# A change to a kernel

A Trainium2 kernel in Tile. Each change is traced through the code before it is run; then its result is given, and at the end why.

## The inputs

From the reference program:

~~~python
kernel_name = 'mk_xattn_seq_d2_seqx_r4_242e9b'
~~~

The reference program's inputs, by name, type and shape:

~~~text
x: float32 [2, 1024, 256]
ctx_1024: float32 [2, 64, 256]
mask_BxS2_ik0: int32 [2, 64]
L0_xattn_sa_ln_g: float32 [256]
L0_xattn_sa_ln_b: float32 [256]
L0_xattn_sa_in_w: float32 [768, 256]
L0_xattn_sa_in_b: float32 [768]
L0_xattn_sa_out_w: float32 [256, 256]
L0_xattn_sa_out_b: float32 [256]
L0_xattn_ca_q_ln_g: float32 [256]
L0_xattn_ca_q_ln_b: float32 [256]
L0_xattn_ca_kv_ln_g: float32 [256]
L0_xattn_ca_kv_ln_b: float32 [256]
L0_xattn_ca_in_w: float32 [768, 256]
L0_xattn_ca_in_b: float32 [768]
L0_xattn_ca_out_w: float32 [256, 256]
L0_xattn_ca_out_b: float32 [256]
L0_xattn_moe_ln_g: float32 [256]
L0_xattn_moe_ln_b: float32 [256]
L0_xattn_router_w: float32 [8, 256]
L0_xattn_router_b: float32 [8]
L0_xattn_e_fc1_w: float32 [8, 1024, 256]
L0_xattn_e_fc1_b: float32 [8, 1024]
L0_xattn_e_fc2_w: float32 [8, 256, 1024]
L0_xattn_e_fc2_b: float32 [8, 256]
L1_xattn_ln0_w: float32 [256]
L1_xattn_ln0_b: float32 [256]
L1_xattn_qkv_w: float32 [768, 256]
L1_xattn_sa_proj_w: float32 [256, 256]
L1_xattn_ln1_w: float32 [256]
L1_xattn_ln1_b: float32 [256]
L1_xattn_q_w: float32 [256, 256]
L1_xattn_k_w: float32 [256, 256]
L1_xattn_v_w: float32 [256, 256]
L1_xattn_ca_proj_w: float32 [256, 256]
L1_xattn_ln2_w: float32 [256]
L1_xattn_ln2_b: float32 [256]
L1_xattn_fc1_w: float32 [1024, 256]
L1_xattn_fc1_b: float32 [1024]
L1_xattn_fc2_w: float32 [256, 1024]
L1_xattn_fc2_b: float32 [256]
~~~

## The kernel

This version passes the check below. Parts that the changes do not touch are left out, as marked.

~~~python
import math
from contextlib import ExitStack
import concourse.bass as bass
import concourse.tile as tile
from concourse import mybir
from concourse.masks import make_identity
from concourse._compat import with_exitstack
F32 = mybir.dt.float32
F32R = mybir.dt.float32r
I32 = mybir.dt.int32
U32 = mybir.dt.uint32
AF = mybir.ActivationFunctionType
ALU = mybir.AluOpType
AX = mybir.AxisListType
PSUM = bass.MemoryType.PSUM
ENG = mybir.EngineType
P = 128
B, S, D, H, DH = 2, 1024, 256, 16, 16
SK = 64
E, DFF = 8, 1024
NT = B * S // P
TB = S // P
SCALE = 0.25
EPS = 1e-5
GUESS = 0x5F3759DF
LEAD = 10
CELL = 3.3
RATE = (1.05, 1.0)
VW = 18
NK = 5
# ... lines 31 to 38 stand in the diff
WIDE = D + 4
LNS = ["sa", "cq", "ckv", "moe", "ln0", "ln1", "ln2"]
C_LN = {n: 4 * i for i, n in enumerate(LNS)}
C_Q = [28 + 8 * i for i in range(4)]
C_K = [32 + 8 * i for i in range(4)]
C_LOW = 136
C_IOTA = 60
C_BASE = 68
C_TOK = 76
C_FILL = 92
C_SLOT = 100
C_TILE = 123
C_RB = 131
# ... lines 52 to 58 stand in the diff
W_O, W_V, W_Q, W_K = 0, 512, 1024, 1536
NSELF = 2048
X_Q, NCROSS = 512, 1024
X_K, X_V, NCTX = 0, 512, 1024
W_B1, W_1, W_2, W_B2 = 0, 8, 2056, 4104
NFF = 4360
class Task:
    def __init__(self, steps, cost, first=-99, last=None, mark=None, after=(), rank=0, light=False):
        self.steps, self.left, self.first, self.light = steps, cost, first, light
        self.soft, self.last = last is None, 9999 if last is None else last
        self.mark, self.after, self.rank = mark, after, rank
class Stream:
    def __init__(self, rate):
        self.tasks, self.made, self.rate = [], set(), rate
    def add(self, steps, cost, **k):
        self.tasks.append(Task(steps, cost, **k))
    def advance(self, t, cell=0):
        cost, wait = next(t.steps, None), None
# ... lines 77 to 80 left out
        if cost is None:
            self.tasks.remove(t)
            self.made.add(t.mark)
        elif cost <= 0.0:
            t.first = max(t.first, cell + max(1, math.ceil(-cost / CELL)))
        else:
            t.left -= cost
            if wait is not None:
                t.first = max(t.first, cell + max(1, math.ceil(wait / CELL)))
            if done:
                self.tasks.remove(t)
                self.made.add(t.mark)
        return cost
    def steady(self, cell, most):
        spent = 0.0
        for t in sorted((t for t in self.tasks if t.light), key=lambda t: -t.rank):
            if spent < most and t.first <= cell and self.made.issuperset(t.after):
# ... lines 98 to 111 left out
        most, cost = self.rate, 0.0
# ... lines 113 to 122 left out
        assert mark in self.made, mark
    def rest(self, later, cell, mark=None):
        now, ready = 0.0, {t: (t.first - cell) * CELL for t in self.tasks}
        while (self.tasks or later) and (mark is None or mark not in self.made):
# ... lines 127 to 158 left out
):
    nc = tc.nc
    const = ctx.enter_context(tc.tile_pool(name="const", bufs=1))
    wpool = ctx.enter_context(tc.tile_pool(name="wpool", bufs=1))
    small = ctx.enter_context(tc.tile_pool(name="small", bufs=2))
# ... lines 164 to 168 left out
    free = list(range(8))
# ... lines 170 to 175 left out
    cols = const.tile([P, NCOL], F32, name="cols")
    def load_x(t, n):
        nc.sync.dma_start(out=x_sb[:, t : t + n, :], in_=x_view[:, t : t + n, :])
    weights = {}
    def load_attention(i):
        of, n, tag = (cross_w, NCROSS, "wc") if i % 2 else (self_w, NSELF, "ws")
        weights[i] = wpool.tile([P, n], F32, tag=tag, name=f"w_att{i}")
# ... lines 183 to 206 left out
    ones = const.tile([P, P], F32, name="ones")
# ... lines 208 to 240 left out
        for _ in range(3):
# ... lines 242 to 257 left out
    def center(src, pair, held, tag, pool=small):
# ... lines 259 to 267 left out
    def turned(xns):
        i, tp = bank()
        tp = tp.rearrange("p (k n) -> p k n", k=2)
# ... lines 271 to 274 left out
    def affine(dst, i, tp, ln):
        c = C_LN[ln]
        for k in range(2):
            nc.scalar.activation(
                dst[:, k, :], tp[:, k, :], AF.Identity,
                bias=cols[:, c + 2 + k : c + 3 + k], scale=cols[:, c + k : c + k + 1],
            )
        free.append(i)
    def norm_task(first, nt, ln, dst, tag, pool=small, held=None, engine=None):
# ... lines 284 to 289 left out
        for t0 in range(0, nt, 2):
# ... lines 291 to 293 left out
            i, tp = turned(xns)
            affine(dst[:, :, t0 * P : (t0 + 2) * P], i, tp, ln)
            yield 1.0, 1.8
    def norm_pairs(first, nt, ln, dst, tag, arrive):
# ... lines 298 to 310 left out
        for n in range(nt // 2):
# ... lines 312 to 315 left out
            i, tp = turned(center(src, (2 * n, 2 * n + 1), (mv, rs), tag))
# ... lines 317 to 387 left out
    def self_attention(layer, tail, heads, arrive, extra, when_ready, beside=None):
# ... lines 389 to 392 left out
        def results_pool():
            side = {"side": "right"} if layer else {}
            return tail.enter_context(tc.tile_pool(name=f"opool{layer}", bufs=2, **side))
        def weights_pool():
            return pools.enter_context(tc.tile_pool(name=f"qpool{layer}", bufs=1, side="right"))
        if layer == 0:
            opool = results_pool()
        vpool = (tail if layer else pools).enter_context(
            tc.tile_pool(name=f"vpool{layer}", bufs=2)
# ... lines 402 to 407 left out
        stage, turn, beginning = [mixture.spare], [0, 1], ExitStack()
# ... lines 409 to 418 left out
        xT, V, ot, sums, acc = {}, {}, {}, {}, {}
# ... lines 420 to 424 left out
        def x_turned(b):
            xT[b] = vpool.tile([P, 2, S], F32, tag="xT", name=f"xT_{names}{b}", bufs=1)
            return xT[b]
        held = []
# ... lines 429 to 474 left out
        def project_heads(b, pair, blk, at, bias, to):
# ... lines 476 to 488 left out
            hi, lo = parts[:, 0], parts[:, 1]
# ... lines 490 to 503 left out
        def keys(b, pair):
            parts = k_parts[4 * layer + 2 * b + pair]
            for blk in range(2):
                to = parts[:, :, 512 * blk : 512 * (blk + 1)]
                yield from project_heads(b, pair, blk, W_K, C_K[att], to)
            yield -2.5
            for g in range(2):
                k = 4 * b + 2 * pair + g
                def load(k=k, g=g):
                    nc.sync.dma_start(
                        out=KS[k % NK].bitcast(F32),
                        in_=parts[:, 64 * g : 64 * (g + 1)].rearrange("l p s -> p l s"),
                    )
                when_free(8 * (k + 4 - NK) + 8 if k >= NK else -99, load)
        def queries(b, qh, pair):
# ... lines 519 to 522 left out
            for g in range(2):
                def load(g=g):
                    for part in range(2):
                        rows = parts[part, 64 * g : 64 * (g + 1)]
                        nc.sync.dma_start(
                            out=QS[2 * pair + g][part].bitcast(F32),
                            in_=rows.unsqueeze(1).to_broadcast([64, 2, 512]),
                        )
                when_free(8 * (h + g - 3) if h >= 4 else -99, load)
        def twice():
            t = staged(1).rearrange("p (n d) -> p n d", d=P)
            for g in range(2):
                for n, at in enumerate((W_Q, W_K)):
                    for k in range(2):
                        lo = at + k * D + 64 * g
# ... lines 538 to 542 left out
        def first_group(g, ws):
# ... lines 544 to 558 left out
            hi, whole = [staged(0)[:, 512 * n : 512 * (n + 1)] for n in range(2)]
            bias = cols[:, C_TWICE + 4 + 2 * layer + g : C_TWICE + 5 + 2 * layer + g]
# ... lines 561 to 574 left out
        def add_heads(b, qh, pair):
            h = 8 * b + 4 * qh + 2 * pair
            last = 8 * h - LEAD - 8
# ... lines 578 to 596 left out
        def finish(h, cell):
# ... lines 598 to 600 left out
            if layer == 0 and h >= 8 * B - 2:
                if g == 3:
                    stream.add(
                        side_by_side([acc.pop(h - 1), acc.pop(h)], ot[b, qh][:, 1, :]), 2.0,
                        mark="compact", rank=80,
# ... lines 606 to 614 left out
            if g % 2 == 1:
                by = opool.tile([P, 512], F32, tag="by", name=f"by_{names}{h}", bufs=1)
# ... lines 617 to 621 left out
                late = 3 + 2 * slow
# ... lines 623 to 659 left out
        def project(b, qh, after=()):
# ... lines 661 to 667 left out
        def score(kind, cell, j):
# ... lines 669 to 672 left out
            if kind == "a":
# ... lines 674 to 676 left out
                to = mx[h][:, qc, j, kh : kh + 1]
# ... lines 678 to 692 left out
        def scores(lanes):
# ... lines 694 to 696 left out
            while any(lanes):
                done = []
                for lane, now in zip(lanes, at):
# ... lines 700 to 707 left out
                    last = now[0] == len(products)
# ... lines 709 to 718 left out
                if wave == 3 or not any(lanes):
                    half = len(emptied) // 2
# ... lines 721 to 730 left out
        def collect(h):
            at = reduced[0] if reduced[0] in free else free[-1]
            top = banks[:, at, :16].rearrange("p (c j) -> p c j", c=4)
            hi, lo = [spread[h % 2][:, :, n::32] for n in range(2)]
            both = mx.pop(h)
# ... lines 736 to 770 left out
        def begin():
# ... lines 772 to 903 left out
    def context_task(layer, w, c, pool):
# ... lines 905 to 909 left out
        if layer == 0:
# ... lines 911 to 913 left out
            i, tp = turned(xns)
            affine(kv, i, tp, "ckv")
        else:
            i, tp = turned([src(t) for t in range(B)])
# ... lines 918 to 933 left out
        for u in range(2):
            for g in range(2):
                bias = C_K[att] + 2 * u + g
# ... lines 937 to 954 left out
        for u in range(2):
            half = slice(SK * u, SK * (u + 1))
# ... lines 957 to 963 left out
    def cross_tasks(stream, layer, n, pool, first):
# ... lines 965 to 968 left out
        held = {}
        def norm():
            xT = held["xT"] = pool.tile([P, 2, 512], F32, tag="cx", name=f"xT_{name}")
# ... lines 972 to 974 left out
        before = [(m, n - 1) for m in ("cross", "asked")] if n > 0 else ["context"]
        stream.add(norm(), 2.0, mark=("cnorm", n), after=before[1:], first=first,
            rank=67 if layer == 0 else 40, light=True)
# ... lines 978 to 981 left out
        stream.add(
            weigh(layer, b, pool, w, name, held), 13.5,
            mark=("weighed", n), after=[("asked", n)], rank=30, light=True,
# ... lines 985 to 989 left out
    def ask(layer, pool, w, name, held):
        att = 2 * layer + 1
        yield -1.4
        xT = held["xT"]
# ... lines 994 to 1009 left out
    def weigh(layer, b, pool, w, name, held):
        kbd, vbd = kbds[layer], vbds[layer]
        q = held["ot"]
        shape = [P, 4 * 2, SK]
        less, pts, whole_scores = {}, {}, set()
        whole = maxima[0]
        def scores(g, n):
            got = [(r, *bank()) for r in (2 * n, 2 * n + 1)]
            masked = layer == 1 and not maxima[0]
            for t in range(4):
# ... lines 1020 to 1028 left out
                for r, _, p in got:
                    rows = slice(32 * r, 32 * r + 32)
# ... lines 1031 to 1045 left out
        def subtract(sc, src, engine, tag):
# ... lines 1047 to 1053 left out
        def mask(g, r):
            if (g, r) in whole_scores:
                sc = less[g, r].rearrange("p (c k) -> p c k", k=SK)
                row = mask_f[:, b * SK : (b + 1) * SK].unsqueeze(1).to_broadcast(shape)
# ... lines 1058 to 1132 left out
        held.update(division=None if whole else division)
# ... lines 1134 to 1140 left out
        if whole:
# ... lines 1142 to 1156 left out
            for now in cells:
                for step, *args in now:
                    step(*args)
                us = sum(costs.get(step, 0.0) for step, *_ in now)
                if us and now is cells[-1]:
# ... lines 1162 to 1164 left out
                elif now is not cells[-1]:
# ... lines 1166 to 1184 left out
    def share(w, name, first, held):
        if held["division"]:
            yield -2.6
            held["division"](1)
            yield 0.55
        yield -1.2
        for t0 in range(0, 4, 2):
            for cost in project_task(held["ot"], w, first + t0, t0, 2):
# ... lines 1193 to 1199 stand in the diff
    def fill(t, n):
        half = t[:, 4 * (n % 2) : 4 * (n % 2) + 4, :]
        if n < 2:
            nc.gpsimd.memset(half[:, :, :], 0.0)
            nc.gpsimd.memset(half[:, :, D + M_E0], -1.0)
            nc.gpsimd.tensor_scalar(
                half[:, :, D + M_TOK], cols[:, C_FILL : C_FILL + 4], 512.0 * n, None, ALU.add
            )
        nc.sync.dma_start(
            out=sorted_rows[512 * n : 512 * n + 512, :].rearrange("(p n) c -> p (n c)", n=4),
            in_=half.rearrange("p n c -> p (n c)"),
        )
    def dispatch_task(unit, pool, counted):
# ... lines 1213 to 1215 left out
        mv, rs = yield from statistics(src, 4, name)
        xd = pool.tile([P, 4, WIDE], F32, tag="dx", name=f"xd_{name}")
        for t in range(4):
            if t == 2 and maxima[0]:
                yield 0.0
            helper().tensor_scalar(
                xd[:, t, :D], src(t), mv[:, t, 0:1], rs[:, t : t + 1], ALU.subtract, ALU.mult
            )
        lg = small.tile([P, 4, E], F32, tag="lg", name=f"lg_{name}")
        yield -5.0 if maxima[0] else -1.8
        hT = pool.tile([P, 2, 512], F32, tag="dh", name=f"hT_{name}")
        for t0 in range(0, 4, 2):
            i, tp = turned([xd[:, t0 + n, :D] for n in range(2)])
            affine(hT[:, :, t0 * P : (t0 + 2) * P], i, tp, "moe")
# ... lines 1230 to 1237 left out
        nc.scalar.activation(lT[:E, :], pl[:E, :], AF.Identity, bias=cols[:E, C_RB : C_RB + 1])
# ... lines 1239 to 1249 left out
        shape = [P, 4, E]
# ... lines 1251 to 1253 left out
        for k in range(2):
# ... lines 1255 to 1258 left out
            first = small.tile([P, 4], F32, tag="first", name=f"first_{name}{k}")
# ... lines 1260 to 1267 left out
        h0, h1 = [h.rearrange("p t e -> p e t") for h in hots]
        chosen = small.tile([P, E, 4], F32, tag="chosen", name=f"chosen_{name}")
        upto = small.tile([P, E, 4], F32, tag="upto", name=f"upto_{name}")
        before = small.tile([P, E, 4], F32, tag="before", name=f"before_{name}")
# ... lines 1272 to 1309 left out
        nc.vector.tensor_tensor(xd[:, :, D + M_G1], ga[:, 1, :], ga[:, 0, :], ALU.mult)
        nc.vector.tensor_copy(xd[:, :, D + M_TOK], cols[:, C_TOK + 4 * unit : C_TOK + 4 * unit + 4])
        yield 0.6
        yield -1.5
        at = small.tile([P, 2, 4], U32, tag="at", name=f"at_{name}")
        for k in range(2):
            mine = small.tile([P, 4, E], F32, tag="mine", name=f"mine_{name}{k}")
            nc.vector.tensor_tensor(mine, hots[k], place.rearrange("p e t -> p t e"), ALU.mult)
# ... lines 1318 to 1320 left out
        for t in range(4):
            for k in range(2):
                apart(
                    "sorted",
                    nc.gpsimd.indirect_dma_start(
                        out=sorted_rows[:, :],
                        out_offset=bass.IndirectOffsetOnAxis(ap=at[:, k, t : t + 1], axis=0),
# ... lines 1328 to 1332 left out
    def expert_tiles(name, least):
        i, pn = bank()
        nc.tensor.matmul(pn[:, :E], lhsT=ones, rhs=inside, start=True, stop=True)
        got = []
        for n, more in enumerate(least):
            count = small.tile([P, E], F32, tag="count", name=f"count_{name}{n}")
            nc.vector.tensor_scalar(count, pn[:, :E], more, None, ALU.add)
            has = small.tile([P, E, E], F32, tag="has", name=f"has_{name}{n}", bufs=1)
            nc.vector.tensor_tensor(
                has,
                count.unsqueeze(2).to_broadcast([P, E, E]),
                cols[:, C_TILE : C_TILE + E].unsqueeze(1).to_broadcast([P, E, E]),
                ALU.is_gt,
            )
            nt = const.tile([P, E], F32, name=f"nt_{name}{n}")
            nc.vector.tensor_reduce(nt, has, AX.X, ALU.add)
# ... lines 1349 to 1375 stand in the diff
            )
# ... lines 1377 to 1385 stand in the diff
            yield -0.9
            nc.vector.tensor_tensor(over, over, end.unsqueeze(1).to_broadcast(shape), ALU.mult)
            nc.vector.tensor_reduce(row, over, AX.X, ALU.add)
            nc.vector.tensor_tensor(row, number, row, ALU.subtract)
            yield -0.9
            nc.vector.tensor_scalar(row, row, begin[:, 0:1], 256.0, ALU.add, ALU.mult)
# ... lines 1392 to 1409 stand in the diff
    class Mixture:
        def __init__(self, slotw, epool):
            self.slotw, self.epool = slotw, epool
            self.caps = []
            self.spare = const.tile([P, W_2], F32, name="spare")
            self.w, self.done, self.ready = ({}, {}), [0, 0], (set(), set())
            self.xs = {}
            self.places, self.ends = [], []
            self.turned = self.nrows = 0
# ... lines 1419 to 1426 stand in the diff
                places.at[0:1, i, n : n + 1],
                engines=[engine],
                min_val=0,
# ... lines 1430 to 1444 stand in the diff
            if half == 0 and s % 3 == 0:
                w = self.spare
# ... lines 1447 to 1456 stand in the diff
                    self.load_rows(0)
                    self.load_weights(0, 0)
                return
            while len(self.xs) < min(self.nrows, self.turned + 3, self.end):
                self.load_rows(len(self.xs))
            known = min(self.ends[-1] if self.ends else 0, self.end)
            most += min(len(w) for w in self.w)
            for s in range(min(known, most)):
                for half in range(2):
                    if s == len(self.w[half]) and s < self.done[half] + 3 - half:
                        self.load_weights(s, half)
        def did(self, s, half):
            self.ready[half].add(s)
# ... lines 1470 to 1512 stand in the diff
                        nc.tensor.matmul(
                            ph[:, n, :], lhsT=w[:, at : at + P], rhs=xT[:, k, :],
                            start=(k == 0), stop=(k == 1),
                        )
# ... lines 1517 to 1539 stand in the diff
                    nc.tensor.matmul(
                        py,
                        lhsT=h1[:, f, h * P : (h + 1) * P],
                        rhs=w[:, f * D : (f + 1) * D],
                        start=(f == 0),
                        stop=(f == 7),
                    )
                    if f < 7 and f % (8 // steps) == 8 // steps - 1:
                        yield 3.5 / steps
                nc.vector.scalar_tensor_tensor(
                    ys[:, h, :], py, gate[:, h : h + 1], b2[:, h, :], ALU.mult, ALU.add
                )
                free.append(i)
                apart(
                    "results",
                    nc.gpsimd.indirect_dma_start(
                        out=results[:, :],
                        out_offset=bass.IndirectOffsetOnAxis(ap=to[:, h : h + 1], axis=0),
                        in_=ys[:, h, :],
# ... lines 1559 to 1565 stand in the diff
            last = units == len(NFULL)
            had = self.places[-1].tiles if self.places else None
            end = NSLOT if last else NFULL[units]
# ... lines 1569 to 1577 stand in the diff
            yield from places.make(pool, f"{units}", n, had, caps, last)
            self.places.append(places)
            self.ends.append(end)
            yield 0.3
            yield -3.0
            self.load(1)
        def rows(self, units):
            self.nrows = NSLOT if units == len(NFULL) else NFULL[units]
            self.load()
            yield -5.0
        def slot(self, s):
            xT, to, gate = self.turn(s)
            yield 0.8
            yield -1.4
            h1 = self.hidden(s)
            yield from self.first(s, xT, h1)
            yield -1.6
            yield from self.second(s, h1, to, gate, steps=2)
        def run(self, lo, hi):
            turned, held = self.next or self.turn(lo), None
            if not self.next:
                yield 0.8
                yield -1.4
            for s in range(lo, hi):
                xT, to, gate = turned
                h1 = self.hidden(s)
# ... lines 1604 to 1627 stand in the diff
            nc.sync.dma_start(
                out=y[:, k], in_=results[r : r + 2 * P, :].rearrange("(t p) d -> p t d", p=P)
            )
    def add_results(y, n, engines):
        xb = x_sb[:, 2 * n : 2 * n + 2, :]
        engines[0].tensor_tensor(y[:, 0], y[:, 0], y[:, 1], ALU.add)
        engines[1].tensor_tensor(xb, xb, y[:, 0], ALU.add)
    def forward_norm(blk, pool, made, ready):
        hT = ready[blk] = pool.tile([P, 2, 512], F32, tag="fx", name=f"hT_f{blk}", bufs=2)
        (w2,) = made[1:]
        yield from norm_task(4 * blk, 4, "ln2", hT, f"f{blk}", engine=nc.gpsimd)
        add_bias(4 * blk, 4, w2[:, W_B2 - W_2 : W_B2 - W_2 + D])
    def forward_task(blk, ready, w1, w2, pool):
        hT = ready[blk]
        name = f"f{blk}"
        h1 = pool.tile([P, 8, 512], F32, tag="fh", name=f"h1_{name}")
        for f in range(8):
            i, ph = bank()
            for k in range(2):
                at = W_1 + k * DFF + f * P
                nc.tensor.matmul(
                    ph, lhsT=w1[:, at : at + P], rhs=hT[:, k, :], start=(k == 0), stop=(k == 1)
                )
            nc.scalar.activation(h1[:, f, :], ph, AF.Gelu, bias=w1[:, W_B1 + f : W_B1 + f + 1])
            free.append(i)
            yield 1.72
        for t0 in range(0, 4, 2):
            i, py = bank()
            py = py.rearrange("p (h d) -> p h d", d=D)
            for n in range(2):
                t = t0 + n
                for f in range(8):
                    nc.tensor.matmul(
                        py[:, n, :],
                        lhsT=h1[:, f, t * P : (t + 1) * P],
# ... lines 1663 to 1677 left out
    def block(layer, tail, heads=None, beside=None):
# ... lines 1679 to 1687 left out
        made, ys, ready = [], [], {}
# ... lines 1689 to 1692 left out
        def extra(stream, vpool, at_cell):
            if layer == 0:
                t = vpool.tile([P, 8, WIDE], F32, tag="v", name="fill")
                nfill = NROWS // 512
                for n in range(nfill):
                    at_cell(n + 2, lambda n=n: fill(t, n))
                at_cell(nfill + 2, lambda: stream.made.add("filled"))
                stream.add(
                    context_task(layer, *context_load(layer, pools["cpool"]), pools["cpool"]), 9.0,
                    last=30, mark="context", light=True,
                )
            else:
                at_cell(104, lambda: made.extend(forward_weights(vpool)))
                stream.made.add("context")
                ys.extend(
                    vpool.tile([P, 2, 2, 2, D], F32, tag="v", name=f"y{i}") for i in range(3)
                )
                for n in range(4):
                    load_results(ys[n // 2][:, n % 2], n)
                def second_batch(n0):
                    for n in range(n0, n0 + 2):
                        load_results(ys[2][:, n % 2], n)
                    for n in range(n0, n0 + 2):
                        add_results(ys[2][:, n % 2], n, (nc.gpsimd, nc.gpsimd))
                    if n0 == 6:
                        stream.made.add("arrived")
                at_cell(0, lambda: second_batch(4))
                at_cell(3, lambda: second_batch(6))
        def when_ready(b, qh, stream, cell):
            n = 2 * b + qh
            cross_tasks(stream, layer, n, pools["cpool"], cell + 1)
            if layer == 0:
                stream.add(
                    dispatch_task(n, pools["dpool"], lambda: stream.made.add(("counted", n))), 7.0,
                    mark=("dispatch", n),
# ... lines 1728 to 1748 left out
        return stream, later, made, ready
    def forward_weights(pool):
        w1 = pool.tile([P, W_2], F32, tag="xT", name="w_ff1", bufs=1)
        nc.sync.dma_start(out=w1, in_=ff_w[E, :, :W_2])
        w2 = pool.tile([P, NFF - W_2], F32, tag="v", name="w_ff2")
        nc.sync.dma_start(out=w2, in_=ff_w[E, :, W_2:])
        return w1, w2
    tail = ExitStack()
    slots = ExitStack()
    slotw, epool = [], []
    mixture = Mixture(slotw, epool)
    stream, later, _, _ = block(0, tail)
# ... lines 1761 to 1763 left out
    for n in range(2):
        epool.append(
            slots.enter_context(tc.tile_pool(name=f"epool{n}", bufs=2 - n, side="right"))
        )
    slotw.append(slots.enter_context(tc.tile_pool(name="slotw", bufs=2, side="right")))
    mixture.load()
    for units in range(2, 5):
        if units > 2:
            stream.add(
                mixture.find(units), 0.3, mark=("found", units), rank=65,
                after=[("counted", units - 1), ("found", units - 1)],
            )
            stream.add(
                mixture.rows(units), 0.0, mark=("rows", units), rank=75,
                after=[("found", units), ("dispatch", units - 1)],
            )
    for s in range(NFULL[-1]):
        units = next(u for u in range(4) if s < NFULL[u])
        stream.add(
            mixture.slot(s), 14.4, mark=("slot", s), rank=10 - s,
            after=[("rows", units)] + ([("slot", s - 2)] if s > 1 else []),
        )
    with ExitStack() as passing:
        xpool = passing.enter_context(tc.tile_pool(name="xpool", bufs=1))
        stream.add(
            context_task(1, *context_load(1, xpool), xpool), 6.0, mark="context1", rank=-20
        )
        stream.rest(later, 64 * B + 2)
    tail.close()
    hpool = ctx.enter_context(tc.tile_pool(name="hpool", bufs=1))
# ... lines 1794 to 1810 stand in the diff
        w1, w2 = made
        fpool = tail.enter_context(tc.tile_pool(name="fpool", bufs=1, side="right"))
        for blk in range(4):
            if blk > 1:
                stream.add(
                    forward_norm(blk, fpool, made, ready), 3.0, mark=("ready", blk),
                    after=[("cross", blk)], rank=40,
                )
            stream.add(
                forward_task(blk, ready, w1, w2, fpool), 28.0, mark=("forward", blk),
                after=[("ready", blk)] + ([("forward", blk - 1)] if blk else []),
            )
        stream.rest(later, 64 * B + 2)
def _layout(inputs):
    import numpy as np
    a = {k: np.asarray(v) for k, v in inputs.items()}
    l0 = {k[len("L0_xattn_") :]: v for k, v in a.items() if k.startswith("L0_xattn_")}
    l1 = {k[len("L1_xattn_") :]: v for k, v in a.items() if k.startswith("L1_xattn_")}
    f32 = np.float32
    def plain(w):
        n = w.shape[0]
        return w.T.reshape(-1, P, n).transpose(1, 0, 2).reshape(P, -1)
    def join(*parts):
        return np.concatenate(parts, axis=1)
    s_in, c_in = np.split(l0["sa_in_w"], 3), np.split(l0["ca_in_w"], 3)
    s_in1 = np.split(l1["qkv_w"], 3)
    self_w = np.stack(
# ... lines 1838 to 1842 left out
    cross_w = np.stack(
# ... lines 1844 to 1848 left out
    ctx_w = np.stack(
# ... lines 1850 to 1858 left out
    ff_w = np.stack(
        [
            np.concatenate(
                [b1.reshape(8, P).T, plain(u), plain(v), np.broadcast_to(b2, (P, D))], axis=1
# ... lines 1863 to 1866 left out
    cols = np.zeros((P, NCOL), f32)
# ... lines 1868 to 1876 left out
    for n, (g, b) in lns.items():
        cols[:, C_LN[n] : C_LN[n] + 2] = g.reshape(2, P).T
        cols[:, C_LN[n] + 2 : C_LN[n] + 4] = b.reshape(2, P).T
    s_b = np.split(l0["sa_in_b"], 3)
    c_b = np.split(l0["ca_in_b"], 3)
    cols[:, C_Q[0] : C_Q[0] + 2] = s_b[0].reshape(2, P).T
    cols[:, C_K[0] : C_K[0] + 2] = s_b[1].reshape(2, P).T
    of = [(np.arange(P) // DH % 2 == u).astype(f32) for u in range(2)]
    cols[:, C_Q[1] : C_Q[1] + 2] = c_b[0].reshape(2, P).T
    for u in range(2):
        cols[:, C_U + u] = of[u]
        cols[:, C_K[1] + 2 * u : C_K[1] + 2 * u + 2] = c_b[1].reshape(2, P).T * of[u][:, None]
    cols[:, C_LOW] = -1.0 * (np.arange(P) % 2)
    for n, bias in enumerate(s_b[:2]):
        for g in range(2):
            cols[:, C_TWICE + 4 * n + g] = np.repeat(bias[64 * g : 64 * (g + 1)], 2)
    cols[:, C_VB : C_VB + 2] = s_b[2].reshape(2, P).T
    cols[:, C_VB + 2 : C_VB + 4] = c_b[2].reshape(2, P).T
    cols[:, C_IOTA : C_IOTA + E] = np.arange(E, dtype=f32)
# ... lines 1896 to 1902 stand in the diff
    for u in range(2):
        for c in range(4):
            picks[SK * u : SK * (u + 1), O_SUM + 6 + 8 * c + u] = 1.0
    for j in range(4):
        for d in range(DH):
            picks[32 * j + d, O_ROWS + DH * j + d] = 1.0
        for half in range(2):
            for c in range(4):
                picks[32 * j + DH, O_PART + 32 * half + 8 * c + 4 * half + j] = 1.0
# ... lines 1912 to 1915 left out
    return {
        "x": a["x"].reshape(B * S, D),
        "ctx": a["ctx_1024"],
        "mask": a["mask_BxS2_ik0"].reshape(1, B * SK),
# ... lines 1920 to 1922 left out
        "att_b": np.stack([l0["sa_out_b"], l0["ca_out_b"]]),
        "ff_w": ff_w,
        "router_w": l0["router_w"].T.reshape(2, P, E).transpose(1, 0, 2),
        "tri": np.triu(np.ones((P, P), f32), 1),
        "cols": cols,
        "picks": picks,
    }
def kernel(**inputs):
# ... lines 1931 to 1933 left out
    from concourse import mybir as _mybir
    from concourse.bass_utils import run_bass_kernel_spmd as _run
    nc = _bacc.Bacc("TRN2", target_bir_lowering=False, num_devices=1)
    arrays, args = {}, []
    for name, a in _layout(inputs).items():
        a = _np.ascontiguousarray(a)
        arrays[f"in_{name}_dram"] = a
        args.append(
            nc.dram_tensor(
                f"in_{name}_dram", a.shape, _mybir.dt.from_np(a.dtype), kind="ExternalInput"
            ).ap()
        )
    args.append(
        nc.dram_tensor("out_0_dram", (B * S, D), _mybir.dt.float32, kind="ExternalOutput").ap()
# ... lines 1948 to 1952 left out
~~~

## The check

Each version is built for the chip and then run in the instruction-level simulator with its race detector on. The run must end, and the outputs must be finite and agree with the reference within bounds. A version can fail by a data race, a semaphore race, a deadlock, NaN or inf, wrong values, a read of memory that it has not written, or a refusal by the build. The simulator fills memory that was never written with NaN and refuses most reads of bytes that still belong to an earlier tile. Tile gives a tile its slot at its first write; tiles of one tag take their slots in the order in which the code first writes them, while other ready work may be reordered; a deadlock over slots is found when the kernel is built. The race detector takes semaphore waits and drains, with what follows from them, as order. Queue order serves between TensorE's matmuls and transposes, except in the row-tile case below; on another engine it does not order a compute instruction's write after an earlier compute instruction's read, whatever the distance. It also counts as data races, when nothing orders them, two engines on one PSUM bank and 32-partition quadrant, reads included; two matmuls from different row tiles of one tiling mode into one bank and quadrant; and two Pool instructions in which different Q7 cores both read or both write the same 16 partitions, the cores being counted from each operand's start partition. A wait on an engine's compute instruction covers its earlier compute instructions. Most reads of SBUF or PSUM bytes last written under another tensor's name are refused, padding included.

## Change 1, to the kernel above

~~~diff
--- before.py
+++ after.py
@@ -31,8 +31,12 @@
 NPAIR = 2 * B * 2 * 2
 NSLOT = 2 * B * S // 256 + E - 1
 NFIRST = 2 * S // 256 + E - 1
+NMID = 2 * S // 256 + E // 2
+NBIG = NFIRST
 NEVEN = 2 * B * S // 256 + E // 2
 NFULL = [max(0, -(-(2 * 512 * u - E * 255) // 256)) for u in range(4)]
+NSHIFT = NFIRST - NMID
+NJOB = NSLOT + NSHIFT + NEVEN - NBIG
 PART = B * S
 NROWS = 18 * 1024
 M_TOK, M_E0, M_G0, M_G1 = range(4)
@@ -52,7 +56,8 @@
 C_VB = 132
 C_U = 137
 C_TWICE = 139
-NCOL = 147
+C_SHIFT = 147
+NCOL = 168
 O_SUM, O_HEAD = 512, 0
 O_ROWS, O_PART = 552, 616
 NPICK = 680
@@ -1193,7 +1198,7 @@
                 yield (cost, None, True) if t0 else cost
     inside = const.tile([P, E], F32, name="inside")
     sorted_rows = tc.dram_tile([NROWS, WIDE], F32, name="sorted_rows")
-    results = tc.dram_tile([2 * B * S + 1024 * NSLOT, D], F32, name="results")
+    results = tc.dram_tile([2 * B * S + 1024 * NJOB, D], F32, name="results")
     def apart(group, ins):
         tc.declare_no_dep(ins.ins, group=group, reason="distinct rows")
         tc.add_to_no_dep_group(group, ins.ins)
@@ -1349,27 +1354,45 @@
             got.append(nt)
         free.append(i)
         return got
-    FULL, ANY = -255.0, 0.0
+    FULL, OVER, ANY = -255.0, -128.0, 0.0
     class Places:
         def make(self, pool, name, n, had, caps, last):
-            shape = [P, n, 2 * E]
-            begin = pool.tile([P, 2 * E + 1], F32, tag="begin", name=f"begin_{name}", bufs=1)
-            end = pool.tile([P, 2 * E], F32, tag="end", name=f"end_{name}", bufs=1)
+            m = len(caps) * E
+            if last:
+                n += NSHIFT
+            shape = [P, n, m]
+            begin = pool.tile([P, m + 1], F32, tag="begin", name=f"begin_{name}", bufs=1)
+            end = pool.tile([P, m], F32, tag="end", name=f"end_{name}", bufs=1)
             if had is None:
                 nc.vector.memset(begin[:, :E], 0.0)
             else:
                 nc.vector.tensor_copy(begin[:, :E], had)
-            nc.vector.tensor_tensor(begin[:, E : 2 * E], caps[0], begin[:, :E], ALU.max)
-            nc.vector.memset(begin[:, 2 * E :], 0.0)
-            nc.vector.tensor_copy(end[:, :E], begin[:, E : 2 * E])
-            nc.vector.tensor_copy(end[:, E:], caps[-1])
+            for i, cap in enumerate(caps[:-1]):
+                nc.vector.tensor_tensor(
+                    begin[:, E * (i + 1) : E * (i + 2)], cap, begin[:, E * i : E * (i + 1)], ALU.max
+                )
+            nc.vector.memset(begin[:, m:], 0.0)
+            nc.vector.tensor_copy(end[:, : m - E], begin[:, E:m])
+            nc.vector.tensor_copy(end[:, m - E :], caps[-1])
             yield -0.9
-            upto = pool.tile([P, 2 * E], F32, tag="ntu", name=f"ntu_{name}", bufs=1)
-            nc.vector.tensor_tensor(upto, end, begin[:, : 2 * E], ALU.subtract)
-            nc.vector.tensor_tensor_scan(upto, ones[:, : 2 * E], upto, 0.0, ALU.mult, ALU.add)
+            upto = pool.tile([P, m], F32, tag="ntu", name=f"ntu_{name}", bufs=1)
+            nc.vector.tensor_tensor(upto, end, begin[:, :m], ALU.subtract)
+            nc.vector.tensor_tensor_scan(upto, ones[:, :m], upto, 0.0, ALU.mult, ALU.add)
             nc.vector.tensor_tensor(end, end, begin[:, 1:], ALU.subtract)
             over = pool.tile(shape, F32, tag="over", name=f"over_{name}", bufs=1)
             number = cols[:, C_SLOT : C_SLOT + n]
+            if last:
+                self.more = const.tile([P, 2], I32, name=f"more_{name}")
+                more = pool.tile([P, 2], F32, tag="more", name=f"moref_{name}", bufs=1)
+                late = more[:, 0:1]
+                nc.vector.tensor_scalar(
+                    late, upto[:, E - 1 : E], float(NMID - NFULL[-1]), None, ALU.is_gt
+                )
+                number = pool.tile([P, n], F32, tag="number", name=f"number_{name}", bufs=1)
+                nc.vector.scalar_tensor_tensor(
+                    number, cols[:, C_SHIFT : C_SHIFT + n], late, cols[:, C_SLOT : C_SLOT + n],
+                    ALU.mult, ALU.add,
+                )
             nc.vector.tensor_tensor(
                 over, number.unsqueeze(2).to_broadcast(shape), upto.unsqueeze(1).to_broadcast(shape),
                 ALU.is_ge,
@@ -1377,9 +1400,12 @@
             self.who = const.tile([P, n], F32, name=f"who_{name}")
             yield -0.9
             row = pool.tile([P, n], F32, tag="row", name=f"row_{name}", bufs=1)
+            past = pool.tile([P, n], F32, tag="past", name=f"past_{name}", bufs=1)
             nc.vector.tensor_reduce(self.who, over, AX.X, ALU.add)
-            nc.vector.tensor_scalar(row, self.who, float(E), -float(E), ALU.is_ge, ALU.mult)
-            nc.vector.tensor_tensor(self.who, self.who, row, ALU.add)
+            nc.vector.tensor_copy(past, self.who)
+            for i in range(1, len(caps)):
+                nc.vector.tensor_scalar(row, past, float(E * i), -float(E), ALU.is_ge, ALU.mult)
+                nc.vector.tensor_tensor(self.who, self.who, row, ALU.add)
             self.at = const.tile([P, 2, n], I32, name=f"at_{name}")
             nc.vector.tensor_scalar(row, self.who, float(E - 1), None, ALU.min)
             nc.vector.tensor_copy(self.at[:, 0, :], row)
@@ -1392,18 +1418,27 @@
             nc.vector.scalar_tensor_tensor(
                 row, self.who, float(PART), row, ALU.mult, ALU.add
             )
+            nc.vector.tensor_scalar(row, row, float(NROWS - 256), None, ALU.min)
             nc.vector.tensor_copy(self.at[:, 1, :], row)
             yield -0.9
             if last:
-                self.used = const.tile([P, 1], I32, name=f"used_{name}")
-                nc.vector.tensor_copy(self.used, upto[:, 2 * E - 1 :])
+                rest = more[:, 1:2]
+                nc.vector.scalar_tensor_tensor(
+                    rest, upto[:, m - 1 :], -float(NEVEN - NBIG), upto[:, 2 * E - 1 : 2 * E],
+                    ALU.add, ALU.max,
+                )
+                nc.vector.scalar_tensor_tensor(
+                    rest, late, -float(NSHIFT), rest, ALU.mult, ALU.add
+                )
+                nc.vector.tensor_scalar(
+                    rest, rest, -float(NBIG - NFULL[-1]), 0.0, ALU.add, ALU.max
+                )
+                nc.vector.tensor_copy(self.more, more)
                 return
             self.tiles = const.tile([P, E], F32, name=f"tiles_{name}")
             nc.vector.tensor_scalar(upto, upto, float(n), None, ALU.min)
             nc.vector.tensor_copy(end, upto)
-            nc.vector.tensor_tensor(
-                end[:, 1:], end[:, 1:], upto[:, : 2 * E - 1], ALU.subtract
-            )
+            nc.vector.tensor_tensor(end[:, 1:], end[:, 1:], upto[:, : m - 1], ALU.subtract)
             nc.vector.tensor_tensor(self.tiles, end[:, :E], end[:, E:], ALU.add)
             if had is not None:
                 nc.vector.tensor_tensor(self.tiles, self.tiles, had, ALU.add)
@@ -1419,8 +1454,15 @@
             self.end = NEVEN
             self.next = None
         def place(self, s):
+            s, _, _ = self.job(s)
+            if s >= NSLOT:
+                return self.places[-1], s - NSLOT + NMID - NFULL[-1]
             g = next(g for g, end in enumerate(self.ends) if s < end)
-            return self.places[g], s - (self.ends[g - 1] if g else 0)
+            return self.places[g], s - (self.ends[g - 1] if g else 0) + NSHIFT * (s >= NMID)
+        def job(self, s):
+            if s >= NSLOT + NSHIFT:
+                return s - NSLOT - NSHIFT + NBIG, P, 1
+            return s, 0, 1 if NBIG <= s < NEVEN else 2
         def number(self, s, i, top, engine=ENG.SP):
             places, n = self.place(s)
             return nc.values_load(
@@ -1430,15 +1472,23 @@
                 max_val=top,
                 skip_runtime_bounds_check_because="made from counts that add up to 4096",
             )
+        def fetch_rows(self, s, xs):
+            _, lo, n = self.job(s)
+            row = self.number(s, 1, NROWS - 256)
+            rows = sorted_rows[bass.ds(row, 256), :].rearrange("(c p) n -> p c n", p=P)
+            nc.sync.dma_start(out=xs[:, :n], in_=rows[:, lo // P : lo // P + n])
+        def fetch_weights(self, s, half, w):
+            n = NFF - W_2 if half else W_2
+            e = self.number(s, 0, E - 1)
+            of = ff_w[bass.ds(e, 1)].rearrange("o p n -> (o p) n")
+            for lo, hi in ((0, n // 2), (n // 2, n)):
+                nc.sync.dma_start(out=w[:, lo:hi], in_=of[:, W_2 * half + lo : W_2 * half + hi])
         def load_rows(self, s):
             if s == 0:
                 xs = const.tile([P, 2, WIDE], F32, name="xs_0")
             else:
                 xs = self.epool[0].tile([P, 2, WIDE], F32, tag="xs", name=f"xs_{s}", bufs=3)
-            row = self.number(s, 1, NROWS - 256)
-            nc.sync.dma_start(
-                out=xs, in_=sorted_rows[bass.ds(row, 256), :].rearrange("(c p) n -> p c n", p=P)
-            )
+            self.fetch_rows(s, xs)
             self.xs[s] = xs
         def load_weights(self, s, half):
             n = NFF - W_2 if half else W_2
@@ -1447,10 +1497,7 @@
             else:
                 w = self.slotw[0].tile([P, n], F32, tag=f"w{half}", name=f"w{half}_slot{s}")
             self.w[half][s] = w
-            e = self.number(s, 0, E - 1)
-            of = ff_w[bass.ds(e, 1)].rearrange("o p n -> (o p) n")
-            for lo, hi in ((0, n // 2), (n // 2, n)):
-                nc.sync.dma_start(out=w[:, lo:hi], in_=of[:, W_2 * half + lo : W_2 * half + hi])
+            self.fetch_weights(s, half, w)
         def load(self, most=NSLOT):
             if not self.slotw:
                 if self.nrows and not self.xs:
@@ -1470,43 +1517,50 @@
             while self.done[half] in self.ready[half]:
                 self.done[half] += 1
             self.load()
-        def turn(self, s):
-            xs = self.xs[s]
-            self.turned += 1
+        def turned_rows(self, s):
+            return self.epool[0].tile([P, 2, 256], F32, tag="xsT", name=f"xsT_{s}")
+        def turn(self, s, xs=None, xT=None):
+            if xs is None:
+                xs = self.xs[s]
+                self.turned += 1
+                xT = self.turned_rows(s)
             places, n = self.place(s)
+            nh = self.job(s)[2]
+            xs = xs[:, :nh]
             i, tp = bank()
-            tp = tp.rearrange("p (k n) -> p k n", k=2)
+            tp = tp[:, : 2 * nh * P].rearrange("p (k n) -> p k n", k=2)
             for k in range(2):
-                for h in range(2):
+                for h in range(nh):
                     nc.tensor.transpose(
                         tp[:, k, h * P : (h + 1) * P], xs[:, h, k * P : (k + 1) * P], ident
                     )
-            xT = self.epool[0].tile([P, 2, 256], F32, tag="xsT", name=f"xsT_{s}")
+            xT = xT[:, :, : nh * P]
             affine(xT, i, tp, "moe")
-            other = small.tile([P, 2], F32, tag="other", name=f"other_{s}")
+            other = small.tile([P, 2], F32, tag="other", name=f"other_{s}")[:, :nh]
             nc.vector.tensor_scalar(
                 other, xs[:, :, D + M_E0], places.who[:, n : n + 1], None, ALU.not_equal
             )
-            to = small.tile([P, 2], U32, tag="to", name=f"to_{s}", bufs=4)
-            tof = small.tile([P, 2], F32, tag="tof", name=f"tof_{s}")
+            to = small.tile([P, 2], U32, tag="to", name=f"to_{s}", bufs=4)[:, :nh]
+            tof = small.tile([P, 2], F32, tag="tof", name=f"tof_{s}")[:, :nh]
             nc.vector.scalar_tensor_tensor(
                 tof, other, float(B * S), xs[:, :, D + M_TOK], ALU.mult, ALU.add
             )
-            none = small.tile([P, 2], F32, tag="none", name=f"none_{s}")
+            none = small.tile([P, 2], F32, tag="none", name=f"none_{s}")[:, :nh]
             nc.vector.tensor_scalar(
                 none, xs[:, :, D + M_E0], 0.0, 1024.0 * s, ALU.is_lt, ALU.mult
             )
             nc.vector.tensor_tensor(to, tof, none, ALU.add)
-            gate = small.tile([P, 2], F32, tag="gate", name=f"gate_{s}", bufs=4)
+            gate = small.tile([P, 2], F32, tag="gate", name=f"gate_{s}", bufs=4)[:, :nh]
             nc.vector.tensor_tensor(gate, xs[:, :, D + M_G1], xs[:, :, D + M_G0], ALU.subtract)
             nc.vector.tensor_tensor(gate, gate, other, ALU.mult)
             nc.vector.tensor_tensor(gate, gate, xs[:, :, D + M_G0], ALU.add)
             return xT, to, gate
-        def first(self, s, xT, h1):
-            w = self.w[0][s]
+        def first(self, s, xT, h1, w=None):
+            again, w = w is not None, self.w[0][s] if w is None else w
+            rows = P * self.job(s)[2]
             for f0 in range(0, 8, 2):
                 i, ph = bank()
-                ph = ph.rearrange("p (h n) -> p h n", n=256)
+                ph = ph.rearrange("p (h n) -> p h n", n=256)[:, :, :rows]
                 for n in range(2):
                     for k in range(2):
                         at = W_1 + k * DFF + (f0 + n) * P
@@ -1517,23 +1571,24 @@
                 for n in range(2):
                     f = f0 + n
                     nc.scalar.activation(
-                        h1[:, f, :], ph[:, n, :], AF.Gelu, bias=w[:, W_B1 + f : W_B1 + f + 1]
+                        h1[:, f, :rows], ph[:, n, :], AF.Gelu, bias=w[:, W_B1 + f : W_B1 + f + 1]
                     )
                 free.append(i)
-                if f0 == 6:
+                if f0 == 6 and not again:
                     self.did(s, 0)
-                yield 1.8
+                yield 1.8 * rows / 256
         def hidden(self, s):
             return self.epool[0].tile([P, 8, 256], F32, tag="h1", name=f"h1_s{s}")
-        def second(self, s, h1, to, gate, steps=1):
-            w = self.w[1][s]
+        def second(self, s, h1, to, gate, steps=1, w=None):
+            again, w = w is not None, self.w[1][s] if w is None else w
+            nh = self.job(s)[2]
             ys = self.epool[0].tile([P, 2, D], F32, tag="ys", name=f"ys_{s}")
             b2 = self.epool[0].tile([P, 2, D], F32, tag="b2", name=f"b2_{s}")
-            for h in range(2):
+            for h in range(nh):
                 nc.vector.tensor_scalar(
                     b2[:, h, :], w[:, W_B2 - W_2 : W_B2 - W_2 + D], gate[:, h : h + 1], None, ALU.mult
                 )
-            for h in range(2):
+            for h in range(nh):
                 i, py = bank()
                 py = py[:, :D]
                 for f in range(8):
@@ -1559,7 +1614,7 @@
                         in_offset=None,
                     ),
                 )
-                if h == 1:
+                if h == nh - 1 and not again:
                     self.did(s, 1)
                 yield 3.5 / steps
         def find(self, units):
@@ -1569,9 +1624,9 @@
             n = end - (self.ends[-1] if self.ends else 0)
             if units == 2:
                 self.caps = expert_tiles("2", (FULL, ANY))
-                caps = self.caps[:1]
+                caps = 2 * self.caps[:1]
             else:
-                caps = [self.caps[last], *expert_tiles(f"{units}", (ANY if last else FULL,))]
+                caps = [self.caps[last], *expert_tiles(f"{units}", (OVER, ANY) if last else (FULL,))]
             yield -0.9
             pool = self.epool[1] if self.epool else const
             places = Places()
@@ -1604,24 +1659,40 @@
                 for n, cost in enumerate(self.first(s, xT, h1)):
                     if n == 1 and s + 1 < NEVEN:
                         turned = self.next = self.turn(s + 1)
-                        cost += 0.8
+                        cost += 0.4 * self.job(s + 1)[2]
                     yield cost
                 if held is not None:
                     yield from self.second(*held)
                 held = (s, h1, to, gate)
             yield -1.6
             yield from self.second(*held)
+        def extra(self, n, top, jobs, weights, rows):
+            used = nc.values_load(
+                self.places[-1].more[0:1, n : n + 1], min_val=0, max_val=top,
+                skip_runtime_bounds_check_because="made from counts that add up to 4096",
+            )
+            with tc.If(used > 0):
+                w, xs = [self.w[half][weights] for half in range(2)], self.xs[rows]
+                xT = self.turned_rows(jobs[0])
+                for s in jobs:
+                    self.fetch_rows(s, xs)
+                    for half in range(2):
+                        self.fetch_weights(s, half, w[half])
+                    turned, to, gate = self.turn(s, xs, xT)
+                    h1 = self.hidden(s)
+                    for _ in self.first(s, turned, h1, w[0]):
+                        pass
+                    for _ in self.second(s, h1, to, gate, w=w[1]):
+                        pass
+                if rows >= self.turned:
+                    self.fetch_rows(rows, xs)
+                    for half in range(2):
+                        self.fetch_weights(weights, half, w[half])
+        def more_first(self):
+            self.extra(0, 1, range(NSLOT, NSLOT + NSHIFT), NMID, NMID + 1)
         def others(self):
-            used = nc.values_load(
-                self.places[-1].used[0:1, 0:1], min_val=0, max_val=NSLOT - NFULL[-1],
-                skip_runtime_bounds_check_because="made from counts that add up to 4096",
-            )
-            with tc.If(used > NEVEN - NFULL[-1]):
-                self.end = NSLOT
-                self.load()
-                for s in range(NEVEN, NSLOT):
-                    for _ in self.slot(s):
-                        pass
+            jobs = [*range(NSLOT + NSHIFT, NJOB), *range(NEVEN, NSLOT)]
+            self.extra(1, NSLOT, jobs, NEVEN - 1, NEVEN - 1)
     def load_results(y, n):
         for k in range(2):
             r = k * B * S + 2 * n * P
@@ -1794,17 +1865,18 @@
     load_attention(2)
     load_attention(3)
     heads = make_heads(hpool, 1)
-    for _ in mixture.run(NFULL[-1], NFIRST):
+    for _ in mixture.run(NFULL[-1], NMID):
         pass
+    mixture.more_first()
     def beside(begin, begin_scores, next_heads):
         both = Stream(0.0)
         both.add(begin(), 30.0, mark="headed", rank=50)
         both.add(begin_scores(), 10.0, mark="begun", rank=50, after=["headed"])
         both.add(next_heads(), 5.2, mark="next", rank=40, after=["headed"])
-        both.add(mixture.run(NFIRST, NEVEN), 72.0, mark="slots")
+        both.add(mixture.run(NMID, NEVEN), 79.0, mark="slots")
         both.rest({}, 0)
+        mixture.others()
         ready_for_exp()
-        mixture.others()
         slots.close()
     with ExitStack() as tail:
         stream, later, made, ready = block(1, tail, heads, beside)
@@ -1896,7 +1968,11 @@
     cols[:, C_BASE : C_BASE + E] = PART * np.arange(E, dtype=f32)
     cols[:, C_TOK : C_TOK + NT] = P * np.arange(NT)[None, :] + np.arange(P)[:, None]
     cols[:, C_FILL : C_FILL + 4] = B * S + 4 * np.arange(P)[:, None] + np.arange(4)[None, :]
-    cols[:, C_SLOT : C_SLOT + NSLOT] = np.arange(NSLOT, dtype=f32)
+    n = NMID - NFULL[-1]
+    numbers = np.arange(NSLOT - NFULL[-1], dtype=f32)
+    late = np.concatenate([numbers[: n + NSHIFT], numbers[n:]])
+    cols[:, C_SLOT : C_SLOT + len(late)] = late
+    cols[:, C_SHIFT + n + NSHIFT : C_SHIFT + len(late)] = NSHIFT
     cols[:, C_TILE : C_TILE + E] = 256 * np.arange(E, dtype=f32)
     cols[:E, C_RB] = l0["router_b"]
     picks = np.zeros((P, NPICK), f32)
~~~

### Trace

1. The hunks in order.
- Constants: NMID, NBIG, NSHIFT and NJOB are new, C_SHIFT = 147, NCOL 147→168.
- `results` is sized by NJOB instead of NSLOT.
- `Places.make`: widths become m = len(caps)*E; new tiles `more`, `number`, `past`; a row clamp; `self.more` replaces `used`.
- Mixture: `place`, `job`, `fetch_rows`, `fetch_weights`; `turn`, `first` and `second` take half-size jobs (tags xsT, to, gate, h1, ys, b2, and the PSUM views).
- `find`: caps with OVER. New `extra` and `more_first`; `others` rewritten.
- The driver splits at NMID, and `ready_for_exp` moves after `others`.
- `_layout`: the C_SLOT and C_SHIFT columns.

2. Constants. 2*B*S//256 = 16, so NSLOT = 23, NFIRST = NBIG = 15, NMID = 12, NEVEN = 20. NFULL = [0, 0, 1, 5], since (2048-2040)/256 rounds up to 1 and (3072-2040)/256 to 5. NSHIFT = 3, and NJOB = 23+3+5 = 31.

3. Do the columns collide? n = 7 and numbers = 0..17, so `late` is 0..9 followed by 7..17, 21 entries. C_SLOT covers 100..120, below C_TILE = 123. C_SHIFT covers 147..167, just inside NCOL = 168. The value 3 sits at indices 10..20. Units 2 and 3 use n = 1 and n = 4, where the entries are still 0..3. No collision.

4. `make` for the last group. n = 18+3 = 21; caps = [caps[1], OVER, ANY], m = 24. `begin` has 25 columns: 0..7 from `had`, 8..15 and 16..23 by the loop, and 24 by the memset. `end` has 24: 0..15 copied from `begin`, 16..23 from ANY. Every column is written before `upto` reads it. For unit 2, `2 * self.caps[:1]` gives m = 16 and the values of the old code; unit 3 also has m = 16.

5. `who` counts 0..24. `past` is copied before the loop, and 8 is taken off at past ≥ 8 and again at past ≥ 16, so 24 becomes 8, the unused mark. Is `more` read unwritten? `late` fills column 0 and `rest` column 1 before `nc.vector.tensor_copy(self.more, more)`. The `late` pointer is a [P,1] fp32 operand, which the Trainium skill's Vector engine page allows; all operands lie in SBUF.

6. Can a row leave `sorted_rows`? An unused number gives 8*2048 + 256*(number - total). At least 16 tiles exist, so total ≥ 11; number reaches 20 when late is set, hence 16384 + 2304 = 18688, above 18176. `nc.vector.tensor_scalar(row, row, float(NROWS - 256), None, ALU.min)` caps it at 18176. A real tile starts at most at 7*2048 + 7*256, so the cap leaves it alone.

7. Do two jobs scatter to the same result rows, the `apart` group having dropped the order between them? Fill rows go to 2048 + token + 1024*s, token 2048..3071, so each job s owns one block of 1024. The greatest is 5119 + 30*1024 = 35839, and `results` has 4096 + 31744 = 35840 rows. `turn` uses the job's own s for the block while `place` maps it. Real rows: slots 15..19 take rows 0..127 (`lo` = 0, n = 1), and jobs 26..30 rows 128..255 of the same tiles. Disjoint.

8. Are all tiles covered? With late = 0, slots 5..11 take numbers 0..6 and slot 12 has index 12-5+3 = 10, which holds 7. With late = 1, jobs 23..25 take indices 7..9, numbers 7..9, and slot 12 takes 10. `late` is set when more than 7 remaining tiles hold rows of the first batch, and 7+3 = 10 reaches its maximum of 15 slots. `rest` is max(total-5, tiles over 128) - 3*late - 10. Slot 15 is number 10 (13 if late), so it turns positive when a half slot has a second half in use or when slot 20 is in use. No token is missed.

9. Halves in `turn`, `first`, `second`. For slot 15, nh = 1: `xs[:, :1]` is loaded and only that is read; tp has 256 columns as [2,128]; xT is written `[:, :, :128]`; `ph[:, :, :rows]` and `h1[:, f, :rows]` have 128 columns; `second` reads h = 0 only. b2, gate, to and ys are touched at column 0. No unwritten byte is read.

10. `more_first`, state after `run(5, 12)`. `turn(12)` was issued during slot 11, so turned = 13 and its xT, to and gate are live. `did(11, 0)` then loads xs up to min(23, 16, 20), so xs[13] exists. w[0] holds 12, 13, 14 and w[1] holds 12, 13. The branch overwrites w[·][12] and xs[13] before their use. Since rows = 13 ≥ turned = 13, the closing `self.fetch_rows(rows, xs)` and `self.fetch_weights(weights, half, w[half])` restore them inside the branch.

11. Can a slot deadlock there? xsT has bufs = 2: xT of 12 holds one, and the branch takes a single xT for all three jobs, leaving no need for a third. After the branch `turn(13)` can take that one. `to` and `gate` have 4 slots: 12 plus 23, 24, 25; when 13 comes, those of finished jobs are free. h1, ys and b2 are not held by anyone, as `second(11)` has been emitted. `[:, :nh]` does not alter the tag. No cycle.

12. `others`. After `run(12, 20)`, xs[19] and w[·][19] are the last tiles of their tags, as self.end stays 20, so nothing has replaced them. rows = 19 < turned = 20, so no refetch is needed. Jobs 26..30, then 20..22, each load before turning; the full jobs write the whole xs and xT. The bounds are 1 for `late` and 23 for `rest`, both kept.

13. Is the spare buffer shared unsafely? w[0] uses it for s = 12, 15, 18; before, 15 and 18 were the ones beside the attention prologue. `stage` names the same buffer, but the lines that choose it for layer 1 are left out. The printed lines show no overwrite.

14. PSUM: in `turn`, `first` and `second` each bank is taken through `bank()` and returned with `free.append(i)` in the emission order of the old code; transposes write fp32 into aligned halves. The two matmul groups in `ph` run one after the other (k = 0, then 1), so neither start clears a group still open.

15. Space: `over` grows from 18*16*4 = 1152 to 21*24*4 = 2016 bytes, with under 400 more for the small tiles and columns. The total cannot be formed from the printed lines.

16. Move of `ready_for_exp`: the Gelu work of `others` now precedes it, and `slots.close()` still follows both. Nothing read there loses a producer.

17. Forecast: no certain fault is found. The riskiest new access is the borrowing of w[·][12] and xs[13] in `more_first`, closed by the refetch under `if rows >= self.turned:`. Left over are the unseen staging lines and the space total. A pass is expected.

Verdict before the run: it passes the check (chance of passing: 77 in 100).

### Result

The version passed the check.

## Why change 1 passed

A near version deadlocked:

~~~text
DeadlockException: Deadlock detected!
Tile xsT_23_8588 (needed by I-8569, BassTileConditionalBlock from kernel.py::1671) is waiting for a slot of tag 'xsT' of pool 'epool0' (bufs=2); only 1 of that tag's slots is held (by xsT_12_8456), but this control-flow block can't start until as many are free as its body uses.
If the tiles on a line above must be live at the same time, raise bufs= for their tag or give some of them another tag.
  line 2021, in kernel: with _tile.TileContext(nc) as tc:
~~~

From that version to this one:

~~~diff
--- before.py
+++ after.py
@@ -1518,8 +1518,11 @@
                 self.done[half] += 1
             self.load()
-        def turn(self, s, xs=None):
+        def turned_rows(self, s):
+            return self.epool[0].tile([P, 2, 256], F32, tag="xsT", name=f"xsT_{s}")
+        def turn(self, s, xs=None, xT=None):
             if xs is None:
                 xs = self.xs[s]
                 self.turned += 1
+                xT = self.turned_rows(s)
             places, n = self.place(s)
             nh = self.job(s)[2]
@@ -1532,5 +1535,5 @@
                         tp[:, k, h * P : (h + 1) * P], xs[:, h, k * P : (k + 1) * P], ident
                     )
-            xT = self.epool[0].tile([P, 2, 256], F32, tag="xsT", name=f"xsT_{s}")[:, :, : nh * P]
+            xT = xT[:, :, : nh * P]
             affine(xT, i, tp, "moe")
             other = small.tile([P, 2], F32, tag="other", name=f"other_{s}")[:, :nh]
@@ -1671,11 +1674,12 @@
             with tc.If(used > 0):
                 w, xs = [self.w[half][weights] for half in range(2)], self.xs[rows]
+                xT = self.turned_rows(jobs[0])
                 for s in jobs:
                     self.fetch_rows(s, xs)
                     for half in range(2):
                         self.fetch_weights(s, half, w[half])
-                    xT, to, gate = self.turn(s, xs)
+                    turned, to, gate = self.turn(s, xs, xT)
                     h1 = self.hidden(s)
-                    for _ in self.first(s, xT, h1, w[0]):
+                    for _ in self.first(s, turned, h1, w[0]):
                         pass
                     for _ in self.second(s, h1, to, gate, w=w[1]):
~~~

The place most likely to break is `more_first`, which emits its `tc.If` while slot 12 is already turned. The xT of slot 12 holds one of the two slots of tag `xsT` and is read only later, by `run(NMID, NEVEN)`.

The message states the rule: the block "can't start until as many are free as its body uses". In the near version each `turn` in the body made its own `xsT` tile, for jobs 23, 24 and 25. That body needed both slots, while `xsT_12_8456` held one and could be released only after the block. Tile therefore found the cycle while building, at `xsT_23_8588`.

Here `xT = self.turned_rows(jobs[0])` is made once in the block and passed to `self.turn(s, xs, xT)`; `turn` makes an `xsT` tile only when `xs is None`. The body uses one slot and one is free. `to` and `gate` fit exactly: three in the body, one held, `bufs=4`. The earlier h1, ys and b2 have had their last readers emitted by `second(*held)`.

The data side is kept by the refetch under `if rows >= self.turned:`: with rows and turned both 13, it restores xs[13] and both halves of w[12].

The trace in hindsight. Step 11 decided it: one held xT, one xT for all three jobs, `bufs=2`. It did not state the message's rule that the block needs its slots free at the start, but its count meets that rule.

Step 15 is false in "under 400 more": `number` and `past` add 168 bytes, `begin`, `end` and `ntu` 96, `row`, `who` and `at` 48, `cols` 84, the two `more` tiles less `used` 12, and the extra `nt` tile 32, which is at least 440 before padding.

Step 8 is loose in "tiles over 128": `upto[:, 2 * E - 1 : 2 * E]` sums the first two groups of columns, so it also counts remaining first-batch tiles of 128 rows or fewer; the step's conclusion stands.

Step 13 rested on left-out staging lines and step 16 on the unprinted `ready_for_exp`. The pass settles both doubts, and the space total, for the simulator and the build; a chip run is not run.

To carry over. When a conditional block is placed while tiles of a rotating tag are still live, count per tag the slots that the tiles made in its body use and check that many can be free before it starts. A tile made on each trip of a loop in the body can take every slot, where one tile shared by the trips takes one.
